# Three-layer compressed interaction network over gathered embeddings, then an MLP

A Trainium2 kernel in raw Bass, and a series of changes to it. Each change is traced through the code, then its result is given.

The kernel walks 32 chunks, each half the channels of a 128-row batch group, through 47 tiles: 20 `PAIRED`, 7 `SQUARED` and 20 `LAST`, one range per layer of the interaction network. The pool engine gathers embeddings, the tensor engine transposes them into `maps2`, and the sync engine spreads copies of them over `spread`, `shifted` and `x_thrice`. For each tile the vector engine forms products; `PLAN` says whether the tile is contracted as plain fp32 (`F`) or as a high and a low float32r part (`V`, `D`, `P`), with the sums held in `zacc`. The scalar engine applies bias and Relu, the vector engine adds up the channels into features, and an MLP at the end, whose first two layers' weights `split_top` splits, gives the output. Raw semaphores order the five engines; a set-up phase on the vector engine prepares the weights and ends with `s_prep`.

## The inputs

The reference program's inputs, by name, type and shape:

~~~text
dense_ctx: float32 [2048, 16]
ids: int32 [2048, 39]
tbl_0: float32 [1000, 16]
tbl_1: float32 [125000, 16]
tbl_2: float32 [1250, 16]
tbl_3: float32 [12500, 16]
tbl_4: float32 [125000, 16]
tbl_5: float32 [1000, 16]
tbl_6: float32 [1000, 16]
tbl_7: float32 [125000, 16]
tbl_8: float32 [1250, 16]
tbl_9: float32 [1250, 16]
tbl_10: float32 [125000, 16]
tbl_11: float32 [125000, 16]
tbl_12: float32 [1000, 16]
tbl_13: float32 [12500, 16]
tbl_14: float32 [1250, 16]
tbl_15: float32 [12500, 16]
tbl_16: float32 [1000, 16]
tbl_17: float32 [1000, 16]
tbl_18: float32 [125000, 16]
tbl_19: float32 [1000, 16]
tbl_20: float32 [125000, 16]
tbl_21: float32 [1250, 16]
tbl_22: float32 [12500, 16]
tbl_23: float32 [1250, 16]
tbl_24: float32 [125000, 16]
tbl_25: float32 [1000, 16]
tbl_26: float32 [12500, 16]
tbl_27: float32 [12500, 16]
tbl_28: float32 [1000, 16]
tbl_29: float32 [12500, 16]
tbl_30: float32 [12500, 16]
tbl_31: float32 [1000, 16]
tbl_32: float32 [125000, 16]
tbl_33: float32 [125000, 16]
tbl_34: float32 [1000, 16]
tbl_35: float32 [12500, 16]
tbl_36: float32 [12500, 16]
tbl_37: float32 [12500, 16]
tbl_38: float32 [1000, 16]
W_top1: float32 [272, 512]
b_top1: float32 [512]
W_top2: float32 [512, 256]
b_top2: float32 [256]
W_top3: float32 [256, 1]
L0_rec_w0: float32 [39, 39, 128]
L0_rec_w1: float32 [39, 64, 128]
L0_rec_w2: float32 [39, 64, 128]
L0_rec_b0: float32 [128]
L0_rec_b1: float32 [128]
L0_rec_b2: float32 [128]
~~~

## The kernel

This version passes the check below. Parts that the changes do not touch are left out, as marked.

~~~python
import numpy as np
import concourse.bass as bass
from concourse import mybir
from concourse.alu_op_type import AluOpType as ALU
from contextlib import ExitStack
BATCH, FIELDS, DIM = 2048, 39, 16
MAPS = 128
HALF = MAPS // 2
ROWS = 128
GROUPS = BATCH // ROWS
CHAN = DIM // 2
COLS = ROWS * CHAN
BANK = 512
CHUNKS = 2 * GROUPS
SHIFTS = FIELDS // 2 + 1
PER0 = 3
N0 = -(-SHIFTS // PER0)
N1 = -(-FIELDS // 2)
TILES = N1 + N0 + N1
TRIPLE = FIELDS * PER0
PERIODS = 2
FLAT = FIELDS * DIM
TURNED = -(-FLAT // 128)
PIECE = 2
PIECES = N1 // PIECE
RING0 = 4
D1, D2, D3, DENSE = 272, 512, 256, 16
CTX = 64 + DENSE
PAIRED = range(0, N1)
SQUARED = range(N1, N1 + N0)
LAST = range(N1 + N0, TILES)
PLAN = "PFPFPFPFDPFDPFDPFDVV" "FFFFFFF" "PFPFPFPFDPFDPFDPFDFV"
SPLIT, ON_DVE = "VDP", "VD"
NP, NH = 8, 5
LATE = 2
LZ = 4
SUB, SUB_D = 3, 2
KEEP_AT = 30
SUM01_AT, SUM2_AT = N1 + LZ + 2, N1 + 1
TURN_AT, COPY_AT, WRITE_AT, GATHER_AT = 13, 15, 16, 20
FIRST_PIECES = 2
OFFSET, AFTER = 3, 12
def layer_of(j):
    return 1 if j in PAIRED else 0 if j in SQUARED else 2
def rows_of(j):
    if j in SQUARED:
        u = j - N1
        return FIELDS * min(PER0, SHIFTS - PER0 * u)
    t = j if j in PAIRED else j - N1 - N0
    return HALF * min(2, FIELDS - 2 * t)
def stacked(j):
    return PLAN[j] == "V" and rows_of(j) == HALF
def rank(j, kinds):
    return sum(PLAN[i] in kinds for i in range(j))
def slot(j, kinds, ring):
    short = -rank(TILES, kinds) % ring
    whole = rank(TILES, kinds) - short * (ring - 1)
    assert whole >= 0
    r = rank(j, kinds)
    return r % ring if r < whole else (r - whole) % (ring - 1)
# ... lines 61 to 67 left out
def earlier(j, kinds, ring):
    for back, upto in ((0, j), (1, TILES)):
        for i in reversed(range(upto)):
            if PLAN[i] in kinds and slot(i, kinds, ring) == slot(j, kinds, ring):
                return back, i
def gather_slots():
    free = [p for p in range(GATHER_AT + 1, 2 * TILES) if PLAN[p % TILES] != "P"]
    among = [p for p in free if p % TILES in SQUARED]
    rest = [p for p in free if p % TILES not in SQUARED]
    need = FIELDS - len(among)
    return sorted(among + [rest[i * len(rest) // need] for i in range(need)])
GATHERS = gather_slots()
DOUBLED = pairs()
FIRST_D = [next((j for j in of if PLAN[j] == "D"), None) for of in (PAIRED, LAST)]
assert all(PLAN[j] != "D" or j + SUB_D <= of[-1] for of in (PAIRED, LAST) for j in of)
class Turn:
    def __init__(self, loop, plus):
        self.loop, self.plus = loop, plus
        self.fixed, self.odd = loop is None, plus % 2
    def shift(self, n):
        return Turn(self.loop, self.plus + n)
    def number(self):
        return self.plus
    def real(self):
        return not self.fixed or 0 <= self.plus < CHUNKS
    def count(self, per, plus):
        return self.linear(2 * per, per * self.plus + plus)
    def group(self, per, plus):
        return self.linear(per, per * (self.plus // 2) + plus)
    def linear(self, per, plus):
        return plus if self.fixed else self.loop * per + plus
# ... lines 99 to 108 left out
def build(nc, a, out):
    f32, f32r, i32 = mybir.dt.float32, mybir.dt.float32r, mybir.dt.int32
    ACT, AX = mybir.ActivationFunctionType, mybir.AxisListType
    ALL = "FVDP"
    plan_f = PLAN.count("F")
    plan_r = TILES - plan_f
    x_periods = nc.dram_tensor("x_periods", (GROUPS, PERIODS, FLAT, ROWS), f32, kind="Internal").ap()
    kept = nc.dram_tensor("features", (GROUPS, 128, 2 * ROWS), f32, kind="Internal").ap()
    ctx = ExitStack()
    with ctx:
        def sb(name, shape, dt=f32):
            return ctx.enter_context(nc.sbuf_tensor(name, shape, dt))
        def ps(name, banks):
            return ctx.enter_context(nc.psum_tensor(name, [128, banks * BANK], f32))
        def sem(name):
            return ctx.enter_context(nc.semaphore(name))
        with nc.sbuf_tensor("spread_r", [128, N1, COLS], f32r) as spread_r:
            pass
        spread = sb("spread", [128, N1, COLS])
        w_plain = sb("w_plain", [128, plan_f, MAPS])
        w_high = sb("w_high", [128, plan_r, MAPS], f32r)
        w_low = sb("w_low", [128, plan_r, MAPS], f32r)
        ident = sb("ident", [128, 128])
        bias = sb("bias", [128, 3])
        mark = sb("mark", [128, 2])
        rows_id = sb("rows_id", [ROWS, FIELDS], i32)
        all_ids = sb("all_ids", [ROWS, GROUPS, FIELDS], i32)
        landed = sb("landed", [ROWS, FIELDS, DIM])
        x = sb("x", [128, TURNED, ROWS])
        shifted = sb("shifted", [TRIPLE, RING0, COLS])
        x_thrice = sb("x_thrice", [TRIPLE, COLS])
        direct01 = sb("direct01", [128, COLS])
        direct2 = sb("direct2", [128, COLS])
        sums = sb("sums", [128, 2, 2, ROWS])
        feat = sb("feat", [128, 2, ROWS])
        with nc.sbuf_tensor("low", [128, NP, COLS], f32r) as low:
            pass
        prod = sb("prod", [128, NP, COLS])
        high = sb("high", [128, NH, COLS], f32r)
        zacc = [ps("zacc_a", 2), ps("zacc_b", 2)]
        maps1, maps2 = ps("maps1", 2), ps("maps2", 2)
        sides = [maps1, maps2]
        s_const = sem("s_const")
        s_wload12 = sem("s_wload12")
        s_wload = sem("s_wload")
        s_zero = sem("s_zero")
        s_prep = sem("s_prep")
        s_fold = sem("s_fold")
        s_first = sem("s_first")
        s_all = sem("s_all")
        s_ids = sem("s_ids")
        s_mark = sem("s_mark")
        s_gather = sem("s_gather")
        s_turned = sem("s_turned")
        s_x = sem("s_x")
        s_written = sem("s_written")
        s_thrice = sem("s_thrice")
        s_shifted = [sem(f"s_shifted{u}") for u in range(N0)]
        s_spread = [sem(f"s_spread{q}") for q in range(PIECES)]
        s_prod = sem("s_prod")
        s_square = sem("s_square")
        s_round = sem("s_round")
        s_lowv = sem("s_lowv")
        s_lowp = sem("s_lowp")
# ... lines 173 to 202 left out
        def low_done(turn, j):
            if PLAN[j] == "P":
                return s_lowp, n_kind(turn, j, "P") + 1
            return s_lowv, n_kind(turn, j, ON_DVE) + 1
        def made(turn, j):
            if PLAN[j] == "D":
                return zacc[(turn.odd + 1) % 2]
            return prod[:, slot(j, ALL, NP), :]
        def n_tile(turn, j, plus=0):
            if turn.fixed and turn.number() < 0:
                return j - N1 + plus
            missing = N0 - LATE if turn.fixed and turn.number() == CHUNKS - 1 and j in LAST else 0
            return turn.count(TILES, N0 + LATE + j - missing + plus)
        def n_late(turn, j):
            return n_tile(turn, j, LATE)
        def tail(of):
            split = [j for j in of if PLAN[j] in SPLIT]
            return split[-1] if split and split[-1] + LATE >= of[-1] else None
        def n_whole(turn, of):
            end = tail(of)
            extra = 1 + (0 if end is None else end + LATE - of[-1])
            return n_tile(turn, of[-1], extra)
        def step_back(turn, j, n):
            for _ in range(n):
                j -= 1
                if j < 0:
                    turn, j = turn.shift(-1), TILES - 1
                    if turn.fixed and turn.number() < 0:
                        return None
                if not has(turn, j):
                    return None
            return turn, j
        def n_prod(turn, j):
            return turn.count(2 * N1, j if j in PAIRED else j - N0)
        def n_square(turn, j):
            return turn.shift(1).count(N0, j - N1)
        def has(turn, j):
            if j in SQUARED:
                return turn.shift(1).real()
            return turn.real()
        def before(turn, j, kinds, ring):
            back, i = earlier(j, kinds, ring)
            then = turn.shift(-back) if back else turn
            if then.fixed and not has(then, i):
                return before(then, i, kinds, ring) if then.number() >= 0 or i in LAST else None
            return then, i
# ... lines 249 to 255 left out
        def mlp(parts, n):
            at[0] += n
            assert at[0] <= N1 * COLS
            return staged[0:parts, at[0] - n:at[0]], staged_r[0:parts, at[0] - n:at[0]]
        def cut(views, shape):
            return [v.rearrange("p (t n) -> p t n", t=shape) for v in views]
# ... lines 262 to 267 left out
        m_ctx = mlp(CTX, BATCH)[1]
        m_w3, m_b1, m_b2, m_ident = mlp(128, 2)[0], mlp(128, 4)[0], mlp(128, 2)[0], mlp(128, 128)[0]
        m_dense = mlp(128, GROUPS * DENSE)[0].rearrange("p (g e) -> p g e", e=DENSE)
        m_feats, m_fl = [v.rearrange("p (g w b) -> p g w b", g=GROUPS, w=2) for v in mlp(128, GROUPS * 2 * ROWS)]
        m_fh = mlp(128, GROUPS * 2 * ROWS)[1].rearrange("p (g w b) -> p g w b", g=GROUPS, w=2)
        m_h1h = cut(mlp(128, 2 * 4 * BANK), 8)[1]
        m_h1, m_h1l = [v[:, 0:4, :].rearrange("p s (h c) -> p (s h) c", c=BANK) for v in (prod, low)]
        m_h2 = prod[:, 4:6, :].rearrange("p s (h c) -> p (s h) c", c=BANK)
        m_y = prod[0:1, 6:8, :].rearrange("p s c -> p (s c)")
        def mlp_bank(k):
            return zacc[k % 4 // 2][:, k % 2 * BANK:(k % 2 + 1) * BANK]
        w0, w1, w2 = a["L0_rec_w0"], a["L0_rec_w1"], a["L0_rec_w2"]
        PER = BANK // ROWS
        FULL = N1 - 1
        block = ctx.enter_context(nc.Block())
        def w0_run(start, n):
            return w0.rearrange("h k s -> (h k) s")[start:start + (n - 1) * (FIELDS + 1) + 1:FIELDS + 1, :]
        @block.sync
        def _(sp):
            ids = a["ids"]
            sp.dma_start(rows_id[:, :], ids[0:ROWS, :]).then_inc(s_first, 16)
            sp.dma_start(all_ids[:, :, :], ids.rearrange("(g p) f -> p g f", p=ROWS)).then_inc(s_all, 16)
            sp.dma_start(ident[:, :], a["ident"]).then_inc(s_const, 16)
            for n, b in enumerate(("L0_rec_b0", "L0_rec_b1", "L0_rec_b2")):
                sp.dma_start(bias[:, n:n + 1], a[b].rearrange("(p o) -> p o", o=1)).then_inc(s_const, 16)
            for w, st in ((w1, st1), (w2, st2)):
                flat = w.rearrange("h k s -> (h k) s")
                sp.dma_start(st[:, 0:FULL, :], flat[0:FULL * 128, :].rearrange("(t p) s -> p t s", p=128)
                             ).then_inc(s_wload12, 16)
                sp.dma_start(st[0:HALF, FULL, :], flat[FULL * 128:, :]).then_inc(s_wload12, 16)
            for u, s, lo, hi in W0_RUNS:
                f, g = (lo - s) % FIELDS, (lo + PER0 * u) % FIELDS
# ... lines 300 to 302 left out
            def group_of(n):
                return n.group(1, 0)
            def write_x(n):
                sp.wait_ge(s_x, n.group(1, 1))
                for k in range(PERIODS):
# ... lines 308 to 310 left out
                    sp.dma_start(to[:, whole:FLAT, :].rearrange("g p b -> (g p) b"), x[0:FLAT - whole, TURNED - 1, :]
                                 ).then_inc(s_written, 16)
            def period(n, first, rows):
                flat = x_periods[bass.ds(group_of(n), 1), :, :, :].rearrange("g k (f d) b -> (g k f) (d b)", d=DIM)
                return flat[first:first + rows, n.odd * COLS:(n.odd + 1) * COLS]
            def load_shifted(n, u):
                for s in range(rows_of(N1 + u) // FIELDS):
                    sp.dma_start(shifted[s * FIELDS:(s + 1) * FIELDS, u % RING0, :], period(n, PER0 * u, FIELDS)
                                 ).then_inc(s_shifted[u], 16)
# ... lines 320 to 326 left out
            def load_spread(n, q):
                for h in range(2):
# ... lines 329 to 331 left out
                    sp.dma_start(spread[h * HALF:(h + 1) * HALF, PIECE * q:PIECE * q + tiles, :],
                                 src.unsqueeze(0).to_broadcast([HALF, tiles, COLS])).then_inc(s_spread[q], 16)
            def emit(turn, j):
                nxt, after = turn.shift(1), turn.shift(2)
                if turn.fixed and turn.number() == -1 and j == 0:
                    write_x(nxt)
                    load_first(nxt)
                    sp.wait_ge(s_prep, 1)
                    for q in range(FIRST_PIECES):
                        load_spread(nxt, q)
                if j == WRITE_AT and not turn.odd and after.real():
                    write_x(after)
                u = j - N1 - 1 + RING0
                if RING0 <= u < N0 and nxt.real():
                    sp.wait_ge(s_square, nxt.count(N0, u - RING0 + 1))
                    load_shifted(nxt, u)
                if turn.fixed and turn.number() == -1 and j == SQUARED[-1]:
                    for q in range(FIRST_PIECES, PIECES):
                        load_spread(nxt, q)
                if j == SQUARED[-1] and after.real():
                    sp.wait_ge(s_square, nxt.count(N0, N0))
                    load_first(after)
                q = (j - LAST[0]) // PIECE
                if j in LAST and (j - LAST[0]) % PIECE == PIECE - 1 and turn.real() and nxt.real():
                    sp.wait_ge(s_prod, n_prod(turn, j) + 1)
                    load_spread(nxt, q)
# ... lines 358 to 381 left out
        def _(pool):
            tables = [a[f"tbl_{f}"] for f in range(FIELDS)]
            nc.gpsimd.memset(mark[:, :], 0.0).then_inc(s_mark, 1)
            def gather(first, last):
                for f in range(first, last):
                    nc.gpsimd.indirect_dma_start(
                        out=landed[:, f, :], out_offset=None, in_=tables[f],
                        in_offset=bass.IndirectOffsetOnAxis(ap=rows_id[:, f:f + 1], axis=0),
                    ).then_inc(s_gather, 16)
            def touch():
                nc.gpsimd.tensor_tensor(mark[:, 0:1], mark[:, 0:1], mark[:, 1:2], ALU.add).then_inc(s_mark, 1)
            def numbers(n, group):
                pool.wait_ge(s_turned, n.group(1, 0))
                pool.wait_ge(s_mark, n.group(2, -1))
                touch()
                nc.gpsimd.tensor_copy(rows_id[:, :], all_ids[:, bass.ds(group, 1), :].rearrange("p g f -> p (g f)")
                                      ).then_inc(s_ids, 1)
                pool.wait_ge(s_ids, n.group(1, 0))
                pool.wait_ge(s_mark, n.group(2, 0))
                touch()
            def low_part(turn, j):
                rows, at_ = rows_of(j), slot(j, ALL, NP)
                pool.wait_ge(s_round, n_kind(turn, j, SPLIT) + 1)
                nc.gpsimd.tensor_tensor(low[0:rows, at_, :], prod[0:rows, at_, :], high[0:rows, slot(j, SPLIT, NH), :],
                                        ALU.subtract).then_inc(s_lowp, 1)
            def emit(turn, j):
                if turn.fixed and turn.number() == -1 and j == 0:
                    pool.wait_ge(s_first, 16)
                    gather(0, FIELDS)
                    pool.wait_ge(s_all, 16)
                    numbers(turn.shift(3), 1)
                    gather(0, 12)
                if PLAN[j] == "P" and has(turn, j):
                    low_part(turn, j)
                if turn.fixed and turn.number() == -1 and j in SQUARED:
                    gather(12 + 2 * (j - N1), 14 + 2 * (j - N1))
                if turn.fixed and turn.number() == 0 and j < 13:
                    gather(26 + j, 27 + j)
                fetched = turn.shift(3 if turn.odd else 4)
                if fetched.real() and (not turn.fixed or turn.number() >= 0):
                    if j == GATHER_AT and not turn.odd:
                        numbers(fetched, fetched.group(1, 0))
                    if turn.odd * TILES + j in GATHERS:
                        f = GATHERS.index(turn.odd * TILES + j)
                        gather(f, f + 1)
            turns(pool, emit, GROUPS - 2)
        @block.scalar
        def _(act):
            act.wait_ge(s_zero, 1)
            for u, s, lo, hi in W0_RUNS:
                if (u, s) != (0, 0):
                    f, g = (lo - s) % FIELDS, (lo + PER0 * u) % FIELDS
                    act.dma_start(st0b[s * FIELDS + lo:s * FIELDS + hi, u, :], w0_run(g * FIELDS + f, hi - lo)
                                  ).then_inc(s_wload, 16)
            def take(turn, layer):
                z = zacc[(turn.odd + {1: 0, 0: 1, 2: 0}[layer]) % 2]
                b = bias[:, layer:layer + 1]
                if layer == 2:
                    act.wait_ge(s_mm, n_whole(turn, LAST))
                    if not turn.fixed or turn.number() > 0:
                        act.wait_ge(s_sum2, turn.count(1, 0))
                    nc.scalar.activation(direct2[:, :], z[:, :], ACT.Relu, bias=b).then_inc(s_z2, 1)
                    return
                if layer == 0:
                    act.wait_ge(s_mm, n_whole(turn, SQUARED))
                    if turn.real():
                        act.wait_ge(s_prod, turn.count(2 * N1, N1))
                        act.wait_ge(s_sum01, turn.count(1, 1))
                    to, keep, s = maps1, HALF, s_z0
                else:
                    act.wait_ge(s_mm, n_whole(turn, PAIRED))
                    if not turn.fixed or turn.number() > 0:
                        act.wait_ge(s_prod, turn.count(2 * N1, 0))
                        act.wait_ge(s_sum01, turn.count(1, 0))
                    to, keep, s = maps2, 0, s_z1
                nc.scalar.activation(to[0:HALF, :], z[0:HALF, :], ACT.Relu, bias=b[0:HALF, :])
                nc.scalar.activation(to[HALF:128, :], z[0:HALF, :], ACT.Relu, bias=b[0:HALF, :])
                nc.scalar.activation(direct01[keep:keep + HALF, :], z[HALF:128, :], ACT.Relu,
                                     bias=b[HALF:128, :]).then_inc(s, 1)
            def copy_x(n):
                act.wait_ge(s_turned, n.group(1, 1))
                if not n.fixed or n.number() > 1:
                    act.wait_ge(s_written, n.group(32 * PERIODS, 0))
                whole = (TURNED - 1) * ROWS
                nc.scalar.activation(x[:, 0:TURNED - 1, :].rearrange("p q b -> p (q b)"), maps2[:, 0:whole], ACT.Copy)
                nc.scalar.activation(x[0:FLAT - whole, TURNED - 1, :], maps2[0:FLAT - whole, whole:whole + ROWS], ACT.Copy
                                     ).then_inc(s_x, 1)
            def emit(turn, j):
                nxt, last = turn.shift(1), turn.shift(-1)
                if turn.fixed and turn.number() == -1 and j == 0:
                    copy_x(nxt)
                    act.wait_ge(s_const, 16 * 4)
                if PLAN[j] in SPLIT and has(turn, j):
                    h, rows = slot(j, SPLIT, NH), rows_of(j)
                    if j in SQUARED:
                        act.wait_ge(s_square, n_square(turn, j) + 1)
                    else:
                        act.wait_ge(s_prod, n_prod(turn, j) + 1)
                    was = before(turn, j, SPLIT, NH)
                    if was:
                        act.wait_ge(*low_done(*was))
                        act.wait_ge(s_mm, (n_late if stacked(was[1]) else n_tile)(*was) + 1)
                    nc.scalar.activation(high[0:rows, h, :], made(turn, j)[0:rows, :], ACT.Copy
                                         ).then_inc(s_round, 1)
                if j == COPY_AT and not turn.odd and turn.shift(2).real():
                    copy_x(turn.shift(2))
                if nxt.real() and j == N1 + N0 - 1 + LZ:
                    take(turn, 0)
                if j == N1 - 1 + LZ and turn.real():
                    take(turn, 1)
                if j == LZ - 1 and last.real():
                    take(last, 2)
                if j == KEEP_AT and not turn.odd and turn.shift(-2).real():
                    done = turn.shift(-2)
                    act.wait_ge(s_feat, done.group(2, 2))
                    act.dma_start(kept[bass.ds(done.group(1, 0), 1), :, :].rearrange("g p c -> p (g c)"),
                                  feat[:, :, :].rearrange("p w b -> p (w b)")).then_inc(s_kept, 16)
            turns(act, emit)
            act.wait_ge(s_feat, 2 * GROUPS)
            act.dma_start(kept[GROUPS - 1, :, :], feat[:, :, :].rearrange("p w b -> p (w b)")).then_inc(s_kept, 16)
            act.wait_ge(s_mlp, 16 * MLP_LOADS)
            act.wait_ge(s_gaps, 1)
            for i in range(2):
                act.wait_ge(s_dense, i + 1)
                for at_ in (0, 32):
                    last = nc.scalar.activation(m_ctx[at_:at_ + DENSE, i * COLS:(i + 1) * COLS],
                                                sides[i][0:DENSE, :], ACT.Copy)
                last.then_inc(s_dense_c, 1)
            def high_features(n):
                act.wait_ge(s_feats[n], 16)
                nc.scalar.activation(m_fh[:, PER * n:PER * (n + 1), :, :], m_feats[:, PER * n:PER * (n + 1), :, :],
                                     ACT.Copy).then_inc(s_fh, 1)
            high_features(0)
            for k, (layer, n, m) in enumerate(MLP_STEPS):
                act.wait_ge(s_h, k + 1)
                bank = mlp_bank(k)
                if layer == 1:
                    i = n % 2 * 4 + m
                    nc.scalar.activation(m_h1[:, i, :], bank, ACT.Relu, bias=m_b1[:, m:m + 1]).then_inc(s_hc, 1)
                    act.wait_ge(s_hc, k + 1)
                    nc.scalar.activation(m_h1h[:, i, :], m_h1[:, i, :], ACT.Copy).then_inc(s_h1h, 1)
                    if m == 0 and n < 3:
                        high_features(n + 1)
                elif layer == 2:
                    nc.scalar.activation(m_h2[:, n % 2 * 2 + m, :], bank, ACT.Relu, bias=m_b2[:, m:m + 1]
                                         ).then_inc(s_hc, 1)
                else:
                    nc.scalar.activation(m_y[0:1, n * BANK:(n + 1) * BANK], bank[0:1, :], ACT.Copy
                                         ).then_inc(s_hc, 1)
        @block.vector
        def _(dve):
            nc.vector.memset(st0b[:, 0, :], 0.0).then_inc(s_zero, 1)
            def staged_tile(j):
                rows = rows_of(j)
                return (st1[0:rows, j, :] if j in PAIRED else st0a[0:rows, j - N1, :] if j in SQUARED
                        else st2[0:rows, j - N1 - N0, :])
            def prepare(tiles, step):
                split = [j for j in tiles if PLAN[j] != "F"]
                for j in tiles:
                    if PLAN[j] == "F":
                        nc.vector.tensor_copy(w_plain[0:rows_of(j), rank(j, "F"), :], staged_tile(j))
                for j in split:
                    if stacked(j):
                        nc.vector.memset(w_low[HALF:128, rank(j, SPLIT), :].bitcast(f32), 0.0)
                        nc.vector.tensor_copy(w_high[HALF:128, rank(j, SPLIT), :], staged_tile(j))
                    last = nc.vector.tensor_copy(w_high[0:rows_of(j), rank(j, SPLIT), :], staged_tile(j))
                if split:
                    last.then_inc(s_fold, 1)
                    dve.wait_ge(s_fold, step)
                for j in split:
                    nc.vector.tensor_tensor(w_low[0:rows_of(j), rank(j, SPLIT), :], staged_tile(j),
                                            w_high[0:rows_of(j), rank(j, SPLIT), :], ALU.subtract)
            dve.wait_ge(s_wload12, 16 * 4)
            prepare([*PAIRED, *LAST], 1)
            dve.wait_ge(s_wload, 16 * N_WLOADS)
            nc.vector.tensor_tensor(st0a[0:TRIPLE, 0:N0 - 1, :], st0a[0:TRIPLE, 0:N0 - 1, :], st0b[0:TRIPLE, 0:N0 - 1, :],
                                    ALU.add)
            fewer = rows_of(N1 + N0 - 1)
            nc.vector.tensor_tensor(st0a[0:fewer, N0 - 1, :], st0a[0:fewer, N0 - 1, :], st0b[0:fewer, N0 - 1, :],
                                    ALU.add).then_inc(s_fold, 1)
            dve.wait_ge(s_fold, 2)
            prepare(SQUARED, 3)
            nc.vector.memset(sums[:, :, :, :], 0.0).then_inc(s_prep, 1)
            def low_part(turn, j):
                rows = rows_of(j)
                whole, top = made(turn, j)[0:rows, :], high[0:rows, slot(j, SPLIT, NH), :]
                dve.wait_ge(s_round, n_kind(turn, j, SPLIT) + 1)
                to = high[HALF:128, slot(j, SPLIT, NH), :] if stacked(j) else low[0:rows, slot(j, ALL, NP), :]
                nc.vector.tensor_tensor(to, whole, top, ALU.subtract).then_inc(s_lowv, 1)
            def product(turn, j):
                if j - 1 in DOUBLED:
                    return
                rows, count = rows_of(j), 2 if j in DOUBLED else 1
                to = made(turn, j)[0:rows, :]
                held = [was for was in (before(turn, i, ALL, NP) for i in range(j, j + count)) if was]
                for was in held:
                    if stacked(was[1]):
                        dve.wait_ge(*low_done(*was))
                held = [was for was in held if not stacked(was[1])]
                if held:
                    late = {was: 0 if PLAN[was[1]] == "F" else LATE for was in held}
                    was = max(held, key=lambda w: w[0].plus * TILES + w[1] + late[w])
                    dve.wait_ge(s_mm, n_tile(*was, late[was]) + 1)
                if j == FIRST_D[0] and (not turn.fixed or turn.number() > 0):
                    dve.wait_ge(s_z2, turn.count(1, 0))
                if j == FIRST_D[1] and turn.shift(1).real():
                    dve.wait_ge(s_z0, turn.count(1, 2))
                if PLAN[j] == "D" and j not in FIRST_D:
                    dve.wait_ge(s_lowv, n_kind(turn, j, ON_DVE))
                if j in SQUARED:
                    u, nxt = j - N1, turn.shift(1)
                    if u == 0:
                        dve.wait_ge(s_thrice, nxt.count(16 * PER0, 16 * PER0))
                    blocks = rows // FIELDS
                    dve.wait_ge(s_shifted[u], nxt.count(16 * blocks, 16 * blocks))
                    nc.vector.tensor_tensor(to, shifted[0:rows, u % RING0, :], x_thrice[0:rows, :],
                                            ALU.mult).then_inc(s_square, 1)
                    return
                t = j if j in PAIRED else j - N1 - N0
                if j in PAIRED:
                    if t == 0:
                        dve.wait_ge(s_z0, turn.count(1, 1))
                    for i in range(t, t + count):
                        if i % PIECE == 0:
                            dve.wait_ge(s_spread[i // PIECE], turn.count(32, 32))
                elif t == 0:
                    dve.wait_ge(s_z1, turn.count(1, 1))
                maps = maps1 if j in PAIRED else maps2
                if count == 2:
# ... lines 611 to 614 left out
                    return
                nc.vector.tensor_tensor(to, spread[0:rows, t, :], maps[0:rows, :], ALU.mult).then_inc(s_prod, 1)
            def channel_sum(turn, which, step):
                src, ready, done = ((direct01, s_z1, s_sum01), (direct2, s_z2, s_sum2))[which]
                if step == 0:
                    dve.wait_ge(ready, turn.count(1, 1))
                    nc.vector.tensor_tensor(src[:, 0:COLS // 2], src[:, 0:COLS // 2], src[:, COLS // 2:COLS], ALU.add
                                            ).then_inc(s_half, 1)
                elif step == 1:
                    dve.wait_ge(s_half, turn.count(4, 2 * which + 1))
                    nc.vector.tensor_tensor(src[:, 0:2 * ROWS], src[:, 0:2 * ROWS], src[:, 2 * ROWS:4 * ROWS],
                                            ALU.add).then_inc(s_half, 1)
                else:
                    dve.wait_ge(s_half, turn.count(4, 2 * which + 2))
                    if not turn.odd and (not turn.fixed or turn.number() > 0):
                        dve.wait_ge(s_feat, turn.count(1, 0))
                    nc.vector.tensor_tensor(sums[:, which, turn.odd, :], src[:, 0:ROWS], src[:, ROWS:2 * ROWS],
                                            ALU.add).then_inc(done, 1)
            def feature(turn, which):
                dve.wait_ge((s_sum01, s_sum2)[which], turn.count(1, 1))
                if which == 0 and (not turn.fixed or turn.number() > 1):
                    dve.wait_ge(s_kept, turn.group(16, 0))
                nc.vector.tensor_tensor(feat[:, which, :],
                                        sums[:, which, 0, :], sums[:, which, 1, :], ALU.add).then_inc(s_feat, 1)
            def emit(turn, j):
                nxt, last = turn.shift(1), turn.shift(-1)
                if has(turn, j):
                    product(turn, j)
                for kind, behind in (("D", SUB_D), ("V", SUB)):
                    then, i = (turn, j - behind) if j >= behind else (last, j - behind + TILES)
                    if PLAN[i] == kind and has(then, i):
                        low_part(then, i)
                if turn.real() and 0 <= j - SUM01_AT < 3:
                    channel_sum(turn, 0, j - SUM01_AT)
                if turn.real() and turn.odd and j == SUM01_AT + 3:
                    feature(turn, 0)
                if turn.fixed and turn.number() == CHUNKS and j == SUB:
                    split_top()
                sum2_at = LZ + 2 if turn.fixed and turn.number() == CHUNKS else SUM2_AT
                if last.real() and 0 <= j - sum2_at < 3:
                    channel_sum(last, 1, j - sum2_at)
                if last.real() and last.odd and j == sum2_at + 3:
                    feature(last, 1)
            def split_top():
                nc.vector.memset(m_wc.bitcast(f32), 0.0)
                nc.vector.memset(m_ctx.bitcast(f32), 0.0).then_inc(s_gaps, 1)
                dve.wait_ge(s_gaps, 1)
                dve.wait_ge(s_mlp, 16 * MLP_LOADS)
                nc.vector.tensor_copy(m_w1h, m_w1)
                for at_ in (0, 64):
                    nc.vector.tensor_copy(m_wc[at_:at_ + DENSE, :], m_w1d)
                nc.vector.tensor_copy(m_w2h, m_w2).then_inc(s_fold, 1)
                dve.wait_ge(s_fold, 4 if any(PLAN[j] != "F" for j in SQUARED) else 3)
                nc.vector.tensor_tensor(m_wc[32:32 + DENSE, :], m_w1d, m_wc[0:DENSE, :], ALU.subtract)
                nc.vector.tensor_tensor(m_w1l, m_w1, m_w1h, ALU.subtract).then_inc(s_top, 1)
                nc.vector.tensor_tensor(m_w2l, m_w2, m_w2h, ALU.subtract).then_inc(s_top, 1)
            turns(dve, emit)
            def low_features(n):
                dve.wait_ge(s_fh, n + 1)
                part = slice(PER * n, PER * (n + 1))
                nc.vector.tensor_tensor(m_fl[:, part, :, :], m_feats[:, part, :, :], m_fh[:, part, :, :],
                                        ALU.subtract).then_inc(s_fl, 1)
            for i in range(2):
                dve.wait_ge(s_dense_c, i + 1)
                cols = slice(i * COLS, (i + 1) * COLS)
                nc.vector.tensor_tensor(m_ctx[64:CTX, cols], sides[i][0:DENSE, :], m_ctx[0:DENSE, cols],
                                        ALU.subtract).then_inc(s_ctx, 1)
            low_features(0)
            for n in range(4):
                for m in range(4):
                    dve.wait_ge(s_h1h, 4 * n + m + 1)
                    i = n % 2 * 4 + m
                    nc.vector.tensor_tensor(m_h1l[:, i, :], m_h1[:, i, :], m_h1h[:, i, :], ALU.subtract
# ... lines 688 to 691 left out
        def _(pe):
            def contract(turn, j):
                layer = layer_of(j)
                z = zacc[(turn.odd + {1: 0, 0: 1, 2: 0}[layer]) % 2]
                rows = rows_of(j)
                of = {1: PAIRED, 0: SQUARED, 2: LAST}[layer]
                first, last = j == of[0], j == of[-1] and tail(of) is None
                if first and layer == 1:
                    pe.wait_ge(s_z0, turn.count(1, 1))
                    if not turn.fixed or turn.number() > 0:
                        pe.wait_ge(s_z1, turn.count(1, 0))
                if first and layer == 0 and turn.real():
                    if not turn.fixed or turn.number() > 0:
                        pe.wait_ge(s_z2, turn.count(1, 0))
                if first and layer == 2:
                    pe.wait_ge(s_z1, turn.count(1, 1))
                def mm(hf, w, x, start, stop):
                    return nc.tensor.matmul(z[:, hf * BANK:(hf + 1) * BANK], w, x[:, hf * BANK:(hf + 1) * BANK],
                                            start=start, stop=stop)
                if PLAN[j] == "F":
                    if j in SQUARED:
                        pe.wait_ge(s_square, n_square(turn, j) + 1)
                    else:
                        pe.wait_ge(s_prod, n_prod(turn, j) + 1)
                    x = prod[0:rows, slot(j, ALL, NP), :]
                    for hf in range(2):
                        done = mm(hf, w_plain[0:rows, rank(j, "F"), :], x, first, last)
                else:
                    h, r = slot(j, SPLIT, NH), rank(j, SPLIT)
                    if stacked(j):
                        return None
                    pe.wait_ge(s_round, n_kind(turn, j, SPLIT) + 1)
                    for hf in range(2):
                        mm(hf, w_low[0:rows, r, :], high[0:rows, h, :], first, False)
                    for hf in range(2):
                        done = mm(hf, w_high[0:rows, r, :], high[0:rows, h, :], False, False)
                return done
            def contract_low(turn, j):
# ... lines 730 to 732 left out
                last = j == tail({1: PAIRED, 0: SQUARED, 2: LAST}[layer])
                pe.wait_ge(*low_done(turn, j))
                x = low[0:rows, slot(j, ALL, NP), :]
                if stacked(j):
# ... lines 737 to 743 left out
                return done
            def turn_x(n):
                pe.wait_ge(s_gather, n.group(16 * FIELDS, 16 * FIELDS))
                if not n.fixed or n.number() > 2:
                    pe.wait_ge(s_prod, n.shift(-2).count(2 * N1, 0))
                nc.tensor.matmul(maps2[:, 0:2], ident[:, :], ident[:, 0:2], start=True, stop=True)
                flat = landed[:, :, :].rearrange("p f d -> p (f d)")
                for q in range(TURNED):
                    n_ = min(128, FLAT - q * 128)
                    done = nc.tensor.transpose(maps2[0:n_, q * ROWS:(q + 1) * ROWS], flat[:, q * 128:q * 128 + n_],
                                               ident[:, :])
                done.then_inc(s_turned, 1)
            def emit(turn, j):
                if turn.fixed and turn.number() == -1 and j == 0:
                    pe.wait_ge(s_const, 16 * 4)
                    turn_x(turn.shift(1))
                if turn.fixed and turn.number() == -1 and j == N1:
                    pe.wait_ge(s_prep, 1)
                if has(turn, j):
                    done = contract(turn, j)
                    then = step_back(turn, j, LATE)
                    if then and PLAN[then[1]] in SPLIT:
                        done = contract_low(*then)
                    done.then_inc(s_mm, 1)
                if turn.fixed and (turn.number(), j) in (
                        (-1, SQUARED[-1]), (CHUNKS - 1, PAIRED[-1]), (CHUNKS - 1, TILES - 1)):
                    for i in range(j - LATE + 1, j + 1):
                        if PLAN[i] in SPLIT:
                            done = contract_low(turn, i)
                        else:
                            done = nc.tensor.matmul(zacc[1 if j in SQUARED else 0][0:2, 0:2], ident[0:2, 0:2], ident[0:2, 0:2],
                                                    start=True, stop=True)
                        done.then_inc(s_mm, 1)
                if j == TURN_AT and not turn.odd and turn.shift(2).real():
                    turn_x(turn.shift(2))
            turns(pe, emit)
            pe.wait_ge(s_mlp, 16 * MLP_LOADS)
            for n in range(4):
                for g in range(PER):
# ... lines 783 to 785 left out
                if n % 2:
                    done.then_inc(s_dense, 1)
            pe.wait_ge(s_z2, CHUNKS)
            pe.wait_ge(s_ctx, 2)
            for k, (layer, n, m) in enumerate(MLP_STEPS):
                if k >= 4:
                    pe.wait_ge(s_hc, k - 3)
                bank = mlp_bank(k)
                ms = slice(m * 128, (m + 1) * 128)
                if layer == 1:
                    if m == 0:
                        pe.wait_ge(s_fl, n + 1)
                    if k == 0:
                        pe.wait_ge(s_top, 1)
                    groups = slice(PER * n, PER * (n + 1))
                    nc.tensor.matmul(bank, m_wc[:, ms], m_ctx[:, n * BANK:(n + 1) * BANK], start=True, stop=False)
# ... lines 802 to 805 left out
                elif layer == 2:
                    if n == m == 0:
                        pe.wait_ge(s_top, 2)
                    for q in range(4):
                        i = n % 2 * 4 + q
                        if m == 0:
                            pe.wait_ge(s_h1l, 4 * n + q + 1)
                        nc.tensor.matmul(bank, m_w2l[:, q, ms], m_h1h[:, i, :], start=q == 0, stop=False)
                        nc.tensor.matmul(bank, m_w2h[:, q, ms], m_h1h[:, i, :], start=False, stop=False)
# ... lines 815 to 821 left out
MLP_LOADS = 10
MLP_STEPS = [(layer, n, m) for layer, n in ((1, 0), (1, 1), (2, 0), (1, 2), (3, 0), (2, 1), (1, 3), (3, 1), (2, 2),
# ... lines 824 to 832 left out
N_WLOADS = 2 * len(W0_RUNS) - sum(u == s == 0 for u, s, _, _ in W0_RUNS)
def kernel(**inputs):
# ... lines 835 to 840 left out
    for name, x in given.items():
        arrays[f"in_{name}"] = x
        args[name] = nc.dram_tensor(f"in_{name}", x.shape, mybir.dt.from_np(x.dtype), kind="ExternalInput").ap()
    out = nc.dram_tensor("out", (BATCH, 1), mybir.dt.float32, kind="ExternalOutput").ap()
# ... lines 845 to 847 left out
~~~

## The check

Each version is built for the chip and then run in the instruction-level simulator with its race detector on. The run must end, and the outputs must be finite and agree with the reference within bounds. A version can fail by a data race (a PSUM bank conflict among them), a semaphore race, a deadlock, NaN or inf, wrong values, a read of memory that it has not written, or a refusal by the build. The simulator fills memory that was never written with NaN and refuses most reads of bytes that still belong to an earlier tile.

## Change 1, to the kernel above

~~~diff
--- before.py
+++ after.py
@@ -131,6 +131,7 @@
         ident = sb("ident", [128, 128])
         bias = sb("bias", [128, 3])
         mark = sb("mark", [128, 2])
+        mark_dve = sb("mark_dve", [128, 2])
         rows_id = sb("rows_id", [ROWS, FIELDS], i32)
         all_ids = sb("all_ids", [ROWS, GROUPS, FIELDS], i32)
         landed = sb("landed", [ROWS, FIELDS, DIM])
@@ -154,6 +155,7 @@
         s_zero = sem("s_zero")
         s_prep = sem("s_prep")
         s_fold = sem("s_fold")
+        s_cast = sem("s_cast")
         s_first = sem("s_first")
         s_all = sem("s_all")
         s_ids = sem("s_ids")
@@ -280,6 +282,13 @@
         PER = BANK // ROWS
         FULL = N1 - 1
         block = ctx.enter_context(nc.Block())
+        def staged_tile(j):
+            rows = rows_of(j)
+            return (st1[0:rows, j, :] if j in PAIRED else st0a[0:rows, j - N1, :] if j in SQUARED
+                    else st2[0:rows, j - N1 - N0, :])
+        def weight_home(j):
+            r = rank(j, SPLIT)
+            return [*zacc, maps1, maps2][r // 8][:, r % 8 * MAPS:(r % 8 + 1) * MAPS]
         def w0_run(start, n):
             return w0.rearrange("h k s -> (h k) s")[start:start + (n - 1) * (FIELDS + 1) + 1:FIELDS + 1, :]
         @block.sync
@@ -433,6 +442,21 @@
                     f, g = (lo - s) % FIELDS, (lo + PER0 * u) % FIELDS
                     act.dma_start(st0b[s * FIELDS + lo:s * FIELDS + hi, u, :], w0_run(g * FIELDS + f, hi - lo)
                                   ).then_inc(s_wload, 16)
+            def cast_weights(tiles):
+                for j in tiles:
+                    rows = rows_of(j)
+                    if PLAN[j] == "F":
+                        last = nc.scalar.activation(w_plain[0:rows, rank(j, "F"), :], staged_tile(j), ACT.Copy)
+                        continue
+                    nc.scalar.activation(weight_home(j)[0:rows, :], staged_tile(j), ACT.Copy)
+                    if stacked(j):
+                        nc.scalar.activation(w_high[HALF:128, rank(j, SPLIT), :], staged_tile(j), ACT.Copy)
+                    last = nc.scalar.activation(w_high[0:rows, rank(j, SPLIT), :], staged_tile(j), ACT.Copy)
+                last.then_inc(s_cast, 1)
+            act.wait_ge(s_wload12, 16 * 4)
+            cast_weights([*PAIRED, *LAST])
+            act.wait_ge(s_fold, 1)
+            cast_weights(SQUARED)
             def take(turn, layer):
                 z = zacc[(turn.odd + {1: 0, 0: 1, 2: 0}[layer]) % 2]
                 b = bias[:, layer:layer + 1]
@@ -531,37 +555,27 @@
         @block.vector
         def _(dve):
             nc.vector.memset(st0b[:, 0, :], 0.0).then_inc(s_zero, 1)
-            def staged_tile(j):
-                rows = rows_of(j)
-                return (st1[0:rows, j, :] if j in PAIRED else st0a[0:rows, j - N1, :] if j in SQUARED
-                        else st2[0:rows, j - N1 - N0, :])
-            def prepare(tiles, step):
-                split = [j for j in tiles if PLAN[j] != "F"]
+            for j in (PAIRED[-1], LAST[-1]):
+                if stacked(j):
+                    nc.vector.memset(w_low[HALF:128, rank(j, SPLIT), :].bitcast(f32), 0.0)
+            nc.vector.memset(sums[:, :, :, :], 0.0)
+            def split_weights(tiles):
                 for j in tiles:
-                    if PLAN[j] == "F":
-                        nc.vector.tensor_copy(w_plain[0:rows_of(j), rank(j, "F"), :], staged_tile(j))
-                for j in split:
-                    if stacked(j):
-                        nc.vector.memset(w_low[HALF:128, rank(j, SPLIT), :].bitcast(f32), 0.0)
-                        nc.vector.tensor_copy(w_high[HALF:128, rank(j, SPLIT), :], staged_tile(j))
-                    last = nc.vector.tensor_copy(w_high[0:rows_of(j), rank(j, SPLIT), :], staged_tile(j))
-                if split:
-                    last.then_inc(s_fold, 1)
-                    dve.wait_ge(s_fold, step)
-                for j in split:
-                    nc.vector.tensor_tensor(w_low[0:rows_of(j), rank(j, SPLIT), :], staged_tile(j),
-                                            w_high[0:rows_of(j), rank(j, SPLIT), :], ALU.subtract)
-            dve.wait_ge(s_wload12, 16 * 4)
-            prepare([*PAIRED, *LAST], 1)
+                    if PLAN[j] != "F":
+                        rows = rows_of(j)
+                        nc.vector.tensor_tensor(w_low[0:rows, rank(j, SPLIT), :], weight_home(j)[0:rows, :],
+                                                w_high[0:rows, rank(j, SPLIT), :], ALU.subtract)
             dve.wait_ge(s_wload, 16 * N_WLOADS)
             nc.vector.tensor_tensor(st0a[0:TRIPLE, 0:N0 - 1, :], st0a[0:TRIPLE, 0:N0 - 1, :], st0b[0:TRIPLE, 0:N0 - 1, :],
                                     ALU.add)
             fewer = rows_of(N1 + N0 - 1)
             nc.vector.tensor_tensor(st0a[0:fewer, N0 - 1, :], st0a[0:fewer, N0 - 1, :], st0b[0:fewer, N0 - 1, :],
                                     ALU.add).then_inc(s_fold, 1)
-            dve.wait_ge(s_fold, 2)
-            prepare(SQUARED, 3)
-            nc.vector.memset(sums[:, :, :, :], 0.0).then_inc(s_prep, 1)
+            dve.wait_ge(s_cast, 1)
+            split_weights([*PAIRED, *LAST])
+            dve.wait_ge(s_cast, 2)
+            split_weights(SQUARED)
+            nc.vector.memset(mark_dve[:, :], 0.0).then_inc(s_prep, 1)
             def low_part(turn, j):
                 rows = rows_of(j)
                 whole, top = made(turn, j)[0:rows, :], high[0:rows, slot(j, SPLIT, NH), :]
@@ -664,7 +678,7 @@
                 for at_ in (0, 64):
                     nc.vector.tensor_copy(m_wc[at_:at_ + DENSE, :], m_w1d)
                 nc.vector.tensor_copy(m_w2h, m_w2).then_inc(s_fold, 1)
-                dve.wait_ge(s_fold, 4 if any(PLAN[j] != "F" for j in SQUARED) else 3)
+                dve.wait_ge(s_fold, 2)
                 nc.vector.tensor_tensor(m_wc[32:32 + DENSE, :], m_w1d, m_wc[0:DENSE, :], ALU.subtract)
                 nc.vector.tensor_tensor(m_w1l, m_w1, m_w1h, ALU.subtract).then_inc(s_top, 1)
                 nc.vector.tensor_tensor(m_w2l, m_w2, m_w2h, ALU.subtract).then_inc(s_top, 1)
@@ -756,9 +770,8 @@
             def emit(turn, j):
                 if turn.fixed and turn.number() == -1 and j == 0:
                     pe.wait_ge(s_const, 16 * 4)
+                    pe.wait_ge(s_prep, 1)
                     turn_x(turn.shift(1))
-                if turn.fixed and turn.number() == -1 and j == N1:
-                    pe.wait_ge(s_prep, 1)
                 if has(turn, j):
                     done = contract(turn, j)
                     then = step_back(turn, j, LATE)
~~~

The change moves the weight casts to the scalar engine, keeps an fp32 copy of each split tile in PSUM through `weight_home`, leaves the subtractions to the vector engine, and renumbers the waits. Two things are to be checked: whether the earlier `s_prep` wait keeps `turn_x` and `contract` off `zacc`, `maps1` and `maps2` until `split_weights` has read them, and whether the `s_cast` and `s_fold` counts cover every producer.

`weight_home` places the 25 split tiles by `rank(j, SPLIT)`: ranks 0-7 in `zacc[0]`, 8-15 in `zacc[1]`, 16-23 in `maps1`, and rank 24, tile 46, in `maps2`. The scalar engine writes all 25 in `cast_weights([*PAIRED, *LAST])`, whose last copy raises `s_cast` to 1, and the vector engine subtracts only after `dve.wait_ge(s_cast, 1)`. `s_prep` is raised by the `mark_dve` memset behind both `split_weights` calls. Both engines' queues are strict FIFO (the Trainium skill, PSUM — Partial Sum Buffer). `pe.wait_ge(s_prep, 1)` stands ahead of `turn_x`, hence ahead of every tensor engine write to these banks.

`s_cast` gets two increments, one per call, against waits of 1 and 2. All `SQUARED` tiles are `F`, so the second call writes only `w_plain` and no bank being read. `s_fold` reaches 1 on the last `st0a` addition, which `act.wait_ge(s_fold, 1)` awaits, and 2 on the `m_w2h` copy, which `split_top` awaits. Each engine raises its first count before it waits on the other's, so no circle forms.

Verdict: it passes the check.

Result: the version passed the check.

## Change 2, to the kernel above

~~~diff
--- before.py
+++ after.py
@@ -664,7 +664,7 @@
                 for at_ in (0, 64):
                     nc.vector.tensor_copy(m_wc[at_:at_ + DENSE, :], m_w1d)
                 nc.vector.tensor_copy(m_w2h, m_w2).then_inc(s_fold, 1)
-                dve.wait_ge(s_fold, 4 if any(PLAN[j] != "F" for j in SQUARED) else 3)
+                dve.wait_ge(s_fold, 4)
                 nc.vector.tensor_tensor(m_wc[32:32 + DENSE, :], m_w1d, m_wc[0:DENSE, :], ALU.subtract)
                 nc.vector.tensor_tensor(m_w1l, m_w1, m_w1h, ALU.subtract).then_inc(s_top, 1)
                 nc.vector.tensor_tensor(m_w2l, m_w2, m_w2h, ALU.subtract).then_inc(s_top, 1)
~~~

The change replaces the conditional threshold of the `s_fold` wait in `split_top` with the constant 4. Two things are to be checked: whether the increments of `s_fold` from `prepare`, the `st0a` additions and `split_top` total at least 4 under this `PLAN`, and whether the wait is released only after the copies into `m_w1h`, `m_wc` and `m_w2h` have finished.

`prepare([*PAIRED, *LAST], 1)` has 25 split tiles and raises `s_fold` once. The second `st0a` addition raises it to 2. `prepare(SQUARED, 3)` works on the part of `PLAN` that reads `"FFFFFFF"`: its `split` list is empty, `if split:` is not taken, and nothing is added. The copy into `m_w2h` in `split_top` adds the third. The printed code holds no other increment of `s_fold`, so the total is 3 against a threshold of 4.

The copies into `m_w1h`, `m_wc` and `m_w2h` are issued ahead of the wait, and the last of them brings the count to 3, but the wait is never released. The vector engine stands there in turn 32 at position 3, the only engine that raises `s_fold`. Its last `feature(last, 1)` was due at position 9, so `s_feat` stays at 31 and the scalar engine never passes `act.wait_ge(s_feat, 2 * GROUPS)`. `s_ctx` is raised only behind the vector engine's turns, so `pe.wait_ge(s_ctx, 2)` holds the tensor engine as well. The run cannot end.

Verdict: it deadlocks.

Result: the version deadlocked.

~~~text
DeadlockException: Deadlock detected!
simulate(): machine quiescent with 17 timeline(s) still parked — deadlock:
  core 0 I-2793: parked on SemWait { wait: SyncWait { sync_type: semaphore, id: 144, ant_name: Some("s_feat"), wait_mode: sem_ge_imm, wait_value: Some(32), wait_reg: None }, receive_overhead_ns: 4 }
  core 0 I-4060: parked on SemWait { wait: SyncWait { sync_type: semaphore, id: 105, ant_name: Some("s_fold"), wait_mode: sem_ge_imm, wait_value: Some(4), wait_reg: None }, receive_overhead_ns: 7 }
  core 0 I-4061: parked on DeviceAcquire { device: Engine { engine: DVE, component: WAIT_STAGE }, role: OTHER, parts: DeviceParts { mask: 65535, mode: 0 } }
  core 0 I-4062: parked on DeviceAcquire { device: Engine { engine: DVE, component: WAIT_STAGE }, role: OTHER, parts: DeviceParts { mask: 65535, mode: 0 } }
[cut]
~~~

## Change 3, to the kernel above

~~~diff
--- before.py
+++ after.py
@@ -756,9 +756,8 @@
             def emit(turn, j):
                 if turn.fixed and turn.number() == -1 and j == 0:
                     pe.wait_ge(s_const, 16 * 4)
+                    pe.wait_ge(s_prep, 1)
                     turn_x(turn.shift(1))
-                if turn.fixed and turn.number() == -1 and j == N1:
-                    pe.wait_ge(s_prep, 1)
                 if has(turn, j):
                     done = contract(turn, j)
                     then = step_back(turn, j, LATE)
~~~

The change moves the tensor engine's wait on `s_prep` from position `N1` of turn -1 to position 0, ahead of the first `turn_x`. Two things are to be checked: whether the vector engine can reach its increment of `s_prep` without anything that follows `turn_x`, such as `s_turned` or `s_x`, and whether the moved wait still precedes every tensor engine read of `w_plain`, `w_high` and `w_low`.

Ahead of its `s_prep` increment the vector engine waits on `s_wload12` (64, from four DMAs of the sync engine), on `s_fold`, which it raises itself, and on `s_wload`. `prepare(SQUARED, 3)` finds no split tile, since all seven are `F`, and skips its wait. The scalar engine issues its `s_wload` DMAs behind `s_zero` alone, ahead of `turns(act, emit)`, where `copy_x` first waits on `s_turned`. The sync engine's weight loops stand ahead of its `emit`, where `write_x` waits on `s_x`. The chain from `s_prep` through `turn_x`, `s_turned`, `copy_x` and `s_x` therefore runs one way and never leads back to the vector engine's set-up.

In turn -1 `turn.real()` is false, so `has` admits only tiles 20 to 26, and the first `contract` comes at position 20, which is `N1`. `turn_x` reads only `landed` and `ident`, covered by `s_gather` and `s_const`. A wait at position 0 is earlier on the same queue. The increment it awaits still sits on the `sums` memset, behind every weight write of `prepare` on the vector engine's FIFO queue.

Verdict: it passes the check.

Result: the version passed the check.
